# A change to a kernel

A Trainium2 kernel in raw Bass. Each change is traced through the code before it is run; then its result is given, and at the end why.

## The inputs

From the reference program:

~~~python
kernel_name = 'mk_early_fusion_embed_d2_tok_img768_r4_28ceae'
~~~

The reference program's inputs, by name, type and shape:

~~~text
x: float32 [32, 3, 96, 96]
x_txt: int32 [32, 128]
mask_BS_i2_0: int32 [32, 128]
L0_tok_W_repr: float32 [5, 3]
L0_tok_b_repr: float32 [5]
L0_tok_W_proj: float32 [5, 192, 256]
L0_tok_b_proj: float32 [5, 192]
L0_txt_token_table: float32 [8000, 192]
L0_txt_segm_table: float32 [3, 192]
L0_attn_Wqkv: float32 [576, 192]
L0_attn_Wproj: float32 [192, 192]
L0_attn_Wv: float32 [16, 256]
L0_attn_bv: float32 [16]
L0_ffn_gate_weight: float32 [8, 192]
L0_ffn_w1: float32 [8, 192, 768]
L0_ffn_b1: float32 [8, 768]
L0_ffn_w2: float32 [8, 768, 192]
L0_ffn_b2: float32 [8, 192]
L1_attn_Wq: float32 [192, 192]
L1_attn_bq: float32 [192]
L1_attn_Wk: float32 [192, 192]
L1_attn_bk: float32 [192]
L1_attn_Wv: float32 [192, 192]
L1_attn_bv: float32 [192]
L1_attn_Wo: float32 [192, 192]
L1_attn_bo: float32 [192]
L1_attn_rel_emb: float32 [65, 16]
L1_ffn_gate_w: float32 [8, 192]
L1_ffn_gate_b: float32 [8]
L1_ffn_W1: float32 [8, 192, 192]
L1_ffn_B1: float32 [8, 192]
L1_ffn_W3: float32 [8, 192, 192]
L1_ffn_B3: float32 [8, 192]
L1_ffn_W2: float32 [8, 96, 192]
L1_ffn_B2: float32 [8, 192]
L1_ffn_Ws1: float32 [192, 192]
L1_ffn_Bs1: float32 [192]
L1_ffn_Ws3: float32 [192, 192]
L1_ffn_Bs3: float32 [192]
L1_ffn_Ws2: float32 [96, 192]
L1_ffn_Bs2: float32 [192]
~~~

## The kernel

This version passes the check below. Parts that the changes do not touch are left out, as marked.

~~~python
from contextlib import ExitStack
import numpy as np
import concourse.bass as bass
from concourse import mybir
# ... lines 5 to 10 stand in the diff
B = 32
NI = 36
NT = 128
T = NI + NT
S = B * T
D = 192
G = 2
GF = D // G
NH = 12
HG = NH // G
HS = D // NH
EPS = 1e-5
SCALE = 0.25
TR = 84
T0 = (0, 80)
# ... lines 26 to 31 left out
def staged(eng, main, parts):
# ... lines 33 to 44 left out
    with eng.Fori(1, B // 2 - 1) as pair:
# ... lines 46 to 59 left out
def rows_of(h, b, j, n):
    return h[bass.ds(b * T + T0[j], n), :]
@stage
def build_attention0(nc, h_in, h_out, c):
    with ExitStack() as ctx:
        def sb(name, shape):
            return ctx.enter_context(nc.sbuf_tensor("a0_" + name, shape, F32))
        def ps(name, shape):
            return ctx.enter_context(nc.psum_tensor("a0_" + name, shape, F32))
        def sem(name):
            return nc.alloc_semaphore(name="a0_" + name)
# ... lines 71 to 83 left out
        half = sb("half", [TR, 2])
# ... lines 85 to 130 left out
        p_c = p_q[0:GF, 0, 0:G * T].rearrange("p (g t) -> p g t", g=G)
# ... lines 132 to 180 left out
        def _(sp):
            sp.wait_ge(cleared, 1)
            for dst, src in consts:
                sp.dma_start(dst, src).then_inc(const_in, 16)
# ... lines 185 to 201 left out
        def _(pool):
# ... lines 203 to 206 left out
            nc.gpsimd.memset(half[:], -0.5).then_inc(cleared, 1)
# ... lines 208 to 212 left out
            def root(b, p):
# ... lines 214 to 217 left out
                nc.gpsimd.tensor_tensor(rstd[:], var_eps[:], half[:], ALU.pow).then_inc(rstd_ready, 1)
                pool.wait_ge(rstd_ready, b + 1)
                nc.gpsimd.tensor_tensor(shift[:], minus[:], rstd[:], ALU.mult).then_inc(shift_ready, 1)
            def sums(b, tail, sets, summed, diag):
                nc.gpsimd.tensor_tensor(sets[:, :, 0:10], tail[:, :, 15:160:16], one[:], ALU.mult).then_inc(summed, 1)
                pool.wait_ge(summed, 4 * b + 1)
                nc.gpsimd.tensor_tensor(sets[:, :, 10:15], sets[:, :, 0:10:2], sets[:, :, 1:10:2], ALU.add
                                        ).then_inc(summed, 1)
                pool.wait_ge(summed, 4 * b + 2)
                nc.gpsimd.tensor_tensor(sets[:, :, 15:17], sets[:, :, 10:14:2], sets[:, :, 11:14:2], ALU.add
                                        ).then_inc(summed, 1)
                pool.wait_ge(summed, 4 * b + 3)
                nc.gpsimd.tensor_tensor(sets[:, :, 17:18], sets[:, :, 15:16], sets[:, :, 16:17], ALU.add
                                        ).then_inc(summed, 1)
                pool.wait_ge(summed, 4 * b + 4)
# ... lines 233 to 249 left out
        def _(dve):
            dve.wait_ge(const_in, 16 * len(consts))
            dve.wait_ge(cleared, 8)
            def statistics(b, p):
# ... lines 254 to 257 left out
                nc.vector.tensor_copy(carrier[:], half[:, 0:1])
                for j in range(2):
                    nc.vector.bn_aggr(mean_var[:, j, :], stats[:, j, :]).then_inc(aggr, 1)
            def scan(src, tail, scanned):
                for g in range(G):
                    nc.vector.tensor_tensor_scan(tail[:, g, :], reset[:], src[:, g, :], 0.0, ALU.mult, ALU.add
# ... lines 264 to 285 left out
            def shift_logits(b, p):
                dve.wait_ge(lg_scaled, 2 * b + 2)
                nc.vector.tensor_reduce(lmax[:], lg[:], AX, ALU.max).then_inc(lmax_ready, 1)
# ... lines 289 to 291 left out
            def sum_weights(b, p):
                dve.wait_ge(exp_done, b + 1)
                nc.vector.reduce_sum(lsum[:], ex[:], AX).then_inc(lsum_ready, 1)
# ... lines 295 to 301 left out
            def context(b, p):
# ... lines 303 to 306 left out
                nc.vector.tensor_tensor(ct[:], tail_part[:], p_c, ALU.add).then_inc(ct_ready, 1)
# ... lines 308 to 370 left out
        def _(pe):
# ... lines 372 to 394 left out
            def heads_out(b, p, r):
                g, odd = ROUNDS[r]
                wait_reuse(pe, outer_ready, NRD * b + r)
                for a in range(3):
                    for m in range(NM):
                        rows = slice(32 * m, 32 * m + 32)
                        src = qkv[p][rows, 2 + g, :] if a < 2 else qkv[p][rows, 4 + g, :]
# ... lines 402 to 493 left out
def build_attention1(nc, h_in, h_out, c, slots):
    with ExitStack() as ctx:
        def sb(name, shape):
            return ctx.enter_context(nc.sbuf_tensor("a1_" + name, shape, F32))
        def ps(name, shape):
            return ctx.enter_context(nc.psum_tensor("a1_" + name, shape, F32))
        def sem(name):
            return nc.alloc_semaphore(name="a1_" + name)
# ... lines 502 to 517 left out
        half = sb("half", [TR, 2])
# ... lines 519 to 546 left out
        p_c = ps("p_c", [128, 512])
# ... lines 548 to 593 left out
        def _(sp):
            for dst, src in consts:
                sp.dma_start(dst, src).then_inc(const_in, 16)
# ... lines 597 to 610 left out
            def clear(b, p):
                sp.dma_start(slots[bass.ds(b * PAD, PAD), :], c["pad"][bass.ds(b * PAD, PAD), :]).then_inc(slots_cleared, 16)
# ... lines 613 to 616 left out
        def _(pool):
            nc.gpsimd.memset(half[:], -0.5).then_inc(cleared, 1)
# ... lines 619 to 626 left out
            def root(b, p):
# ... lines 628 to 630 left out
                nc.gpsimd.tensor_tensor(rstd[:], var_eps[:], half[:], ALU.pow).then_inc(rstd_ready, 1)
# ... lines 632 to 653 left out
        def _(dve):
# ... lines 655 to 661 left out
            nc.vector.memset(p_c[:, NQUAD * TP:512], 1.0).then_inc(prepared, 1)
# ... lines 663 to 704 left out
            def main(b, p, place):
                for k in range(NGR):
# ... lines 707 to 709 left out
                    nc.vector.tensor_reduce(ntop[0:rows, QG * k:QG * k + n],
                                            p_s[0:rows, k % 2, 0:n * T].rearrange("p (i t) -> p i t", i=n),
                                            AX, ALU.max, negate=True).then_inc(ntop_ready, 1)
                    place((k, 1))
            def turn_sums(b, p):
                dve.wait_ge(context_done, b + 1)
                nc.vector.transpose(sums_t[:].rearrange("p a b -> p (a b)"), p_c[:]).then_inc(sums_turned, 1)
# ... lines 717 to 783 left out
        def _(pe):
# ... lines 785 to 864 left out
            def context(b, p):
# ... lines 866 to 869 left out
                for quad in range(NQUAD):
                    for j in range(2):
                        for i in range(HQ):
                            h = HQ * quad + i
                            mm = nc.tensor.matmul(
                                p_c[32 * i:32 * i + 32, quad * TP:(quad + 1) * TP], v_one[p][0:TOWN[j], j, h, :],
# ... lines 876 to 894 left out
NTILE = S // 128
CH = 4
NCH = NTILE // CH
E0 = 8
H0 = 768
M0 = H0 // 128
KEPT = 2 * S
# ... lines 902 to 904 left out
NCHK = -(-(KEPT + 8 * (PC - 1) - PC + 1) // PC)
# ... lines 906 to 909 left out
def in_pairs(eng, step):
    for p in range(2):
        step(p, p)
    with eng.Fori(1, NTILE // 2) as pair:
        for p in range(2):
            step(pair * 2 + p, p)
    step(NTILE - 1, 0)
@stage
def build_norm(nc, pre, h_in, ident_in, gate_in, t, order, more):
    with ExitStack() as ctx:
        def sb(name, shape):
            return ctx.enter_context(nc.sbuf_tensor(pre + name, shape, F32))
        def sem(name):
            return nc.alloc_semaphore(name=pre + name)
# ... lines 924 to 929 left out
        pairs = [range(i, min(i + 2, NTILE)) for i in range(0, NTILE, 2)]
# ... lines 931 to 936 left out
        half = sb("half", [128, NTILE])
# ... lines 938 to 940 left out
        loaded = sem("loaded")
        more_in = sem("more_in")
        h_loaded = [sem(f"h_loaded{k}") for k in range(len(groups))]
        half_ready = sem("half_ready")
# ... lines 945 to 955 left out
        def _(sp):
            for k, tiles in enumerate(groups):
                part = slice(tiles[0], tiles[-1] + 1)
                sp.dma_start(h[:, part, :], h_in.rearrange(order, p=128)[:, part, :]).then_inc(h_loaded[k], 16)
                if k == 0:
                    sp.dma_start(ident[:], ident_in).then_inc(loaded, 16)
                    sp.dma_start(wg[:], gate_in).then_inc(loaded, 16)
            for dst, src in more:
                sp.dma_start(dst, src).then_inc(more_in, 16)
# ... lines 965 to 967 left out
        def _(pool):
            nc.gpsimd.memset(half[:], -0.5).then_inc(half_ready, 1)
            pool.wait_ge(half_ready, 1)
            for k, tiles in enumerate(groups):
                part = slice(tiles[0], tiles[-1] + 1)
                pool.wait_ge(var_ready, k + 1)
                nc.gpsimd.tensor_tensor(rstd[:, part], var[:, part], half[:, part], ALU.pow).then_inc(rstd_ready, 1)
        @block.vector
        def _(dve):
# ... lines 977 to 1002 left out
            for k, tiles in enumerate(groups):
# ... lines 1004 to 1008 left out
            for b, tiles in enumerate(banks):
# ... lines 1010 to 1013 left out
        def _(act):
            for n, pair in enumerate(pairs):
# ... lines 1016 to 1020 left out
        def _(pe):
            pe.wait_ge(loaded, 32)
            def turn(n):
                pe.wait_ge(xn_ready, pairs[n][-1] + 1)
                wait_reuse(pe, xt_copied, n - 1)
                w = 128 * len(pairs[n])
                for k, i in enumerate(pairs[n]):
# ... lines 1028 to 1041 left out
            for n, pair in enumerate(pairs):
# ... lines 1043 to 1046 left out
def expert_softmax(nc, dve, vec, at, exp_done, logits, shifted, stat, n):
    wide = [128, NTILE, n]
    nc.vector.tensor_reduce(stat[:], logits[:], AX, ALU.max).then_inc(vec, 1)
    dve.wait_ge(vec, at + 1)
    nc.vector.tensor_tensor(shifted[:], logits[:], stat[:].unsqueeze(2).broadcast_to(wide), ALU.subtract
                            ).then_inc(vec, 1)
    dve.wait_ge(exp_done, 1)
    nc.vector.reduce_sum(stat[:], shifted[:], AX).then_inc(vec, 1)
    dve.wait_ge(vec, at + 3)
    nc.vector.reciprocal(stat[:], stat[:]).then_inc(vec, 1)
    dve.wait_ge(vec, at + 4)
    nc.vector.tensor_tensor(logits[:], shifted[:], stat[:].unsqueeze(2).broadcast_to(wide), ALU.mult
                            ).then_inc(vec, 1)
    dve.wait_ge(vec, at + 5)
    return at + 5
@stage
def build_gate0(nc, c, t):
    with ExitStack() as ctx:
        def sb(name, shape, dt=F32):
# ... lines 1066 to 1089 stand in the diff
        p_r = ctx.enter_context(nc.psum_tensor("g0_p_r", [128, 512], F32))
        p_t = ctx.enter_context(nc.psum_tensor("g0_p_t", [128, 512], F32))
        loaded = sem("loaded")
        cleared = sem("cleared")
        vec = sem("vec")
        shift_done = sem("shift_done")
        exp_done = sem("exp_done")
# ... lines 1097 to 1112 stand in the diff
            act.wait_ge(vec, 2)
# ... lines 1114 to 1146 stand in the diff
                                         ALU.mult, ALU.add).then_inc(vec, 1)
            dve.wait_ge(vec, at + 5)
            nc.vector.tensor_tensor(before[:], before[:], tie_rank[:], ALU.subtract).then_inc(vec, 1)
            dve.wait_ge(vec, at + 6)
            nc.vector.tensor_tensor(tie_rank[:], p_r[:, 0:E0 * NTILE], before[:], ALU.add).then_inc(vec, 1)
            dve.wait_ge(vec, at + 7)
            nc.vector.scalar_tensor_tensor(before[:], tie_rank[:], room[:], ties[:].rearrange("p e t -> p (e t)"),
                                           ALU.is_lt, ALU.mult).then_inc(vec, 1)
            dve.wait_ge(vec, at + 8)
            nc.vector.tensor_tensor(above[:], above[:], before[:].rearrange("p (e t) -> p e t", e=E0), ALU.add
                                    ).then_inc(vec, 1)
            dve.wait_ge(vec, at + 9)
            nc.vector.tensor_tensor(gate[:], score[:].rearrange("p e t -> p t e"),
# ... lines 1160 to 1171 stand in the diff
@stage
def build_gate1(nc, c, t):
    with ExitStack() as ctx:
        def sb(name, shape, dt=F32):
            return ctx.enter_context(nc.sbuf_tensor("g1_" + name, shape, dt))
        def sem(name):
            return nc.alloc_semaphore(name="g1_" + name)
        E, GR, ET, FAR_OFF = E1 - 1, (E1 - 1) // 2, (E1 - 1) * NTILE, 65536.0
        logits, sel, slot, rows, late = t["logits"], t["sel"], t["slot"], t["rows"], t["late"]
        prob = logits[:].rearrange("p t e -> p e t")
        shifted = sb("shifted", [128, NTILE, E])
        stat = sb("stat", [128, NTILE])
        bias = sb("bias", [128, E])
        biased = sb("biased", [128, NTILE, E])
        group = sb("group", [128, NTILE, GR])
# ... lines 1187 to 1195 left out
        lower = sb("lower", [128, 128])
# ... lines 1197 to 1199 left out
        ones = sb("ones", [128, 128])
        tot = sb("tot", [128, ET])
        before = sb("before", [128, E, NTILE])
# ... lines 1203 to 1208 left out
        low = sb("low", [128, E, NTILE])
        high = sb("high", [128, E, NTILE])
# ... lines 1211 to 1216 left out
        loaded = sem("loaded")
# ... lines 1218 to 1220 left out
        counted = sem("counted")
        vec = sem("vec")
# ... lines 1223 to 1225 left out
        def _(sp):
            sp.dma_start(bias[:], c["gate_b"].broadcast_to([128, E])).then_inc(loaded, 16)
            sp.dma_start(earlier[:], c["earlier"]).then_inc(loaded, 16)
            sp.dma_start(number[:], c["number"].broadcast_to([128, E])).then_inc(loaded, 16)
            for dst, src in ((lower[:], c["lower"]), (iota[:], c["iota"]), (starts[:], c["starts"]),
                             (dest[:], c["dest"])):
                sp.dma_start(dst, src).then_inc(table_in, 16)
        @block.gpsimd
        def _(pool):
            nc.gpsimd.memset(ones[:], 1.0).then_inc(ones_ready, 1)
        @block.tensor
        def _(pe):
# ... lines 1238 to 1241 left out
            nc.tensor.matmul(p_t[:, 0:ET], ones[:], flat, start=True, stop=True)
            nc.tensor.matmul(p_r[:, 0:ET], lower[:], flat, start=True, stop=True).then_inc(counted, 1)
# ... lines 1244 to 1248 left out
        def _(dve):
# ... lines 1250 to 1257 left out
            def ranks(x, n, out):
                a = better[:].rearrange("p t i j -> p t (i j)")[:, :, 0:n * n].rearrange("p t (i j) -> p t i j", i=n)
                q = equal[:].rearrange("p t i j -> p t (i j)")[:, :, 0:n * n].rearrange("p t (i j) -> p t i j", i=n)
                for i in range(n):
                    mine = x[:, :, i:i + 1].broadcast_to([128, NTILE, n])
                    nc.vector.tensor_tensor(a[:, :, i, :], x, mine, ALU.is_gt).then_inc(vec, 1)
                    nc.vector.tensor_tensor(q[:, :, i, :], x, mine, ALU.is_equal).then_inc(vec, 1)
# ... lines 1265 to 1273 left out
                link(nc.vector.reduce_sum(out, a, AX))
            dve.wait_ge(loaded, 48)
# ... lines 1276 to 1280 left out
            link(nc.vector.tensor_scalar(out_of_group[:], out_of_group[:], 2.0, -1e30, ALU.is_ge, ALU.mult))
            for i in range(2):
                link(nc.vector.tensor_tensor(biased[:, :, i:E:2], biased[:, :, i:E:2], out_of_group[:], ALU.add))
            for k in range(2):
                link(nc.vector.tensor_reduce(top[:], biased[:], AX, ALU.max))
                link(nc.vector.tensor_tensor(at_top[:], biased[:], top[:].unsqueeze(2).broadcast_to([128, NTILE, E]),
                                             ALU.is_equal))
                link(nc.vector.tensor_tensor(at_top[:], at_top[:], number[:].unsqueeze(1)
                                             .broadcast_to([128, NTILE, E]), ALU.mult))
                link(nc.vector.tensor_reduce(lowest[:], at_top[:], AX, ALU.min))
                link(nc.vector.tensor_tensor(hot[k][:], at_top[:], lowest[:].unsqueeze(2)
                                             .broadcast_to([128, NTILE, E]), ALU.is_equal))
# ... lines 1293 to 1299 left out
            dve.wait_ge(counted, 1)
            side(nc.vector.reduce_sum(cnt[:], p_t[:, 0:ET].rearrange("p (e t) -> p e t", e=E), AX))
            link(nc.vector.tensor_copy(tot[:], p_t[:, 0:ET]))
            flat = before[:].rearrange("p e t -> p (e t)")
            side(nc.vector.tensor_tensor(above[:], cnt[:].unsqueeze(2).broadcast_to([128, E, NTILE]),
                                         starts[:].unsqueeze(1).broadcast_to([128, E, NTILE]), ALU.is_gt))
            link(nc.vector.tensor_tensor_scan(flat, ones[:, 0:1].broadcast_to([128, ET]), tot[:], 0.0,
                                              ALU.mult, ALU.add))
            side(nc.vector.reduce_sum(n_ch[:], above[:], AX))
            link(nc.vector.tensor_tensor(flat, flat, tot[:], ALU.subtract))
            side(nc.vector.tensor_tensor_scan(end_ch[:], ones[:, 0:E], n_ch[:], 0.0, ALU.mult, ALU.add))
            link(nc.vector.tensor_tensor(pos[:], p_r[:, 0:ET].rearrange("p (e t) -> p e t", e=E), before[:], ALU.add))
            link(nc.vector.tensor_tensor(base[:], end_ch[:], n_ch[:], ALU.subtract))
            side(nc.vector.tensor_tensor(over[:], iota[:, 0:NCH1].unsqueeze(2).broadcast_to([128, NCH1, E - 1]),
                                         end_ch[:, 0:E - 1].unsqueeze(1).broadcast_to([128, NCH1, E - 1]), ALU.is_ge))
            link(nc.vector.scalar_tensor_tensor(base[:], base[:], 128.0, before[:, :, 0], ALU.mult, ALU.subtract))
            link(nc.vector.tensor_tensor(pos[:], pos[:], base[:].unsqueeze(2).broadcast_to([128, E, NTILE]), ALU.add))
            side(nc.vector.scalar_tensor_tensor(low[:], pos[:], -FAR_OFF, sel[:], ALU.add, ALU.mult))
            link(nc.vector.tensor_tensor(high[:], pos[:], sel[:], ALU.mult))
            side(nc.vector.tensor_reduce(first[:], low[:].rearrange("p e t -> p t e"), AX, ALU.min))
            link(nc.vector.tensor_reduce(last[:], high[:].rearrange("p e t -> p t e"), AX, ALU.max))
            side(nc.vector.tensor_scalar(slot[:, 0, :], first[:], FAR_OFF, None, ALU.add))
            side(nc.vector.tensor_copy(slot[:, 1, :], last[:]))
            side(nc.vector.tensor_tensor(low[:], low[:], first[:].unsqueeze(1).broadcast_to([128, E, NTILE]),
                                         ALU.is_equal))
            link(nc.vector.tensor_tensor(high[:], high[:], last[:].unsqueeze(1).broadcast_to([128, E, NTILE]),
                                         ALU.is_equal))
            side(nc.vector.tensor_tensor(low[:], low[:], prob, ALU.mult))
            link(nc.vector.tensor_tensor(high[:], high[:], prob, ALU.mult))
            side(nc.vector.reduce_sum(rows[:, :, D], low[:].rearrange("p e t -> p t e"), AX))
            side(nc.vector.reduce_sum(late[:, :, 0], high[:].rearrange("p e t -> p t e"), AX))
            side(nc.vector.tensor_copy(rows[:, :, D + 1], dest[:, 0, :]))
            side(nc.vector.tensor_copy(late[:, :, 1], dest[:, 1, :]))
            link(nc.vector.reduce_sum(chunk_f[:], over[:], AX))
            link(nc.vector.tensor_copy(t["expert"][:], chunk_f[:]))
@stage
def build_dispatch(nc, pre, w2_rows, picks, c, t, h_out, rows):
    with ExitStack() as ctx:
        def sb(name, shape, dt=F32):
            return ctx.enter_context(nc.sbuf_tensor(pre + name, shape, dt))
        def sem(name):
            return nc.alloc_semaphore(name=pre + name)
        E, ET = 8, 8 * NTILE
        gate, table, chosen = t["gate"], t["table"], t["chosen"]
        lower = sb("lower", [128, 128])
        iota = sb("iota", [128, 128])
        part = sb("part", [128, 2])
        dummy = sb("dummy", [128, SLOTS])
        starts = sb("starts", [128, MAX_CH])
        ones = sb("ones", [128, 128])
# ... lines 1350 to 1352 left out
        before = sb("before", [128, E, NTILE])
# ... lines 1354 to 1364 left out
        this = sb("this", [128, E, NTILE])
# ... lines 1366 to 1377 left out
        loaded = sem("loaded")
        cleared = sem("cleared")
        stored = sem("stored")
        vec = sem("vec")
        sel_ready = sem("sel_ready")
        counted = sem("counted")
# ... lines 1384 to 1387 left out
        consts = [(lower[:], c["lower"]), (iota[:], c["iota"]), (part[:], c["part"]), (dummy[:], c["dummy"]),
# ... lines 1389 to 1391 left out
        def _(sp):
            for dst, src in consts:
                sp.dma_start(dst, src).then_inc(loaded, 16)
# ... lines 1395 to 1403 left out
        def _(pool):
            nc.gpsimd.memset(ones[:], 1.0).then_inc(cleared, 1)
            nc.gpsimd.memset(zeros[:], 0.0).then_inc(cleared, 1)
        @block.vector
        def _(dve):
# ... lines 1409 to 1413 left out
            nc.vector.tensor_scalar(sel[:], gate[:, :, 0:E].rearrange("p t e -> p e t"), 0.0, None, ALU.is_gt
                                    ).then_inc(sel_ready, 1)
            dve.wait_ge(loaded, 16 * len(consts))
            dve.wait_ge(cleared, 2)
            dve.wait_ge(counted, 1)
            link(nc.vector.tensor_copy(tot[:], p_t[:, 0:ET]))
            flat = before[:].rearrange("p e t -> p (e t)")
            link(nc.vector.tensor_tensor_scan(flat, ones[:, 0:1].broadcast_to([128, ET]), tot[:], 0.0,
                                              ALU.mult, ALU.add))
            link(nc.vector.tensor_tensor(flat, flat, tot[:], ALU.subtract))
            link(nc.vector.reduce_sum(cnt[:], tot[:].rearrange("p (e t) -> p e t", e=E), AX))
            link(nc.vector.tensor_tensor(above[:], cnt[:].unsqueeze(2).broadcast_to([128, E, MAX_CH]),
                                         starts[:].unsqueeze(1).broadcast_to([128, E, MAX_CH]), ALU.is_gt))
            link(nc.vector.reduce_sum(n_ch[:], above[:], AX))
            link(nc.vector.tensor_tensor_scan(end_ch[:], ones[:, 0:E], n_ch[:], 0.0, ALU.mult, ALU.add))
            link(nc.vector.tensor_tensor(base[:], end_ch[:], n_ch[:], ALU.subtract))
            link(nc.vector.scalar_tensor_tensor(base[:], base[:], float(PC), before[:, :, 0], ALU.mult, ALU.subtract))
# ... lines 1431 to 1440 left out
            else:
# ... lines 1442 to 1445 left out
                for k in range(picks):
                    link(nc.vector.scalar_tensor_tensor(this[:], earlier[:], float(k), sel[:], ALU.is_equal, ALU.mult))
                    link(nc.vector.tensor_tensor(term[:], this[:], lo_all[:], ALU.mult))
                    link(nc.vector.reduce_sum(lo[:, :, k], term[:].rearrange("p e t -> p t e"), AX))
# ... lines 1450 to 1459 left out
            def step(i, p):
                wait_reuse(dve, listed, i - 1)
                for hot, x, n, ready in ((hi_hot, hi, SLOTS, hi_ready), (lo_hot, lo, 128, lo_ready)):
                    nc.vector.tensor_tensor(
                        hot[p][:], iota[:, 0:n].unsqueeze(1).broadcast_to([128, picks, n]),
                        x[:, bass.ds(i, 1), :].rearrange("p a e -> p (a e)").unsqueeze(2).broadcast_to([128, picks, n]),
                        ALU.is_equal).then_inc(ready, 1)
# ... lines 1467 to 1476 left out
        def _(act):
            act.wait_ge(loaded, 16 * len(consts))
            def step(i, p):
# ... lines 1480 to 1487 left out
        def _(pe):
            pe.wait_ge(loaded, 16 * len(consts))
# ... lines 1490 to 1493 left out
            nc.tensor.matmul(p_t[:, 0:ET], ones[:], flat, start=True, stop=True).then_inc(counted, 1)
            def step(i, p):
# ... lines 1496 to 1516 left out
def build_sparse0(nc, c, t, rows, h_out):
    with ExitStack() as ctx:
        def sb(name, shape, dt=F32):
            return ctx.enter_context(nc.sbuf_tensor("s0_" + name, shape, dt))
        def sem(name):
            return nc.alloc_semaphore(name="s0_" + name)
# ... lines 1523 to 1561 left out
        def _(pool):
# ... lines 1563 to 1581 left out
            def step(i, s):
# ... lines 1583 to 1598 left out
        def _(dve):
# ... lines 1600 to 1606 left out
            def step(i, s):
# ... lines 1608 to 1614 left out
                nc.vector.reduce_sum(gate_s[s][:], picked[:], AX).then_inc(gate_ready, 1)
# ... lines 1616 to 1637 left out
        def _(act):
            def step(i, s):
# ... lines 1640 to 1648 left out
        def _(pe):
# ... lines 1650 to 1678 left out
            def step(i, s):
# ... lines 1680 to 1692 left out
def build_shared(nc, c, t, slots):
    with ExitStack() as ctx:
        def sb(name, shape):
            return ctx.enter_context(nc.sbuf_tensor("sh_" + name, shape, F32))
        def sem(name):
            return nc.alloc_semaphore(name="sh_" + name)
# ... lines 1699 to 1731 left out
        def _(sp):
            for dst, src in ((w13[:], c["shared_w13"]), (w2[:], c["shared_w2"]), (b13[:], c["shared_b13"])):
                sp.dma_start(dst, src).then_inc(w_in, 16)
# ... lines 1735 to 1748 left out
        def _(act):
            act.wait_ge(w_in, 48)
            def step(i, n):
# ... lines 1752 to 1763 left out
        def _(dve):
            dve.wait_ge(w_in, 48)
            def step(i, n):
# ... lines 1767 to 1821 left out
def build_sparse1(nc, c, t, slots, picked, h_out):
    with ExitStack() as ctx:
        def sb(name, shape, dt=F32):
            return ctx.enter_context(nc.sbuf_tensor("s1_" + name, shape, dt))
        def sem(name):
            return nc.alloc_semaphore(name="s1_" + name)
# ... lines 1828 to 1852 left out
        kept = sem("kept")
# ... lines 1854 to 1874 left out
        summed = [sem(f"summed{i}") for i in range(len(parts))]
# ... lines 1876 to 1878 left out
        def _(sp):
            for ch in range(NPAIR):
                if ch >= NX:
                    sp.wait_ge(turned, ch - NX + 1)
                    sp.wait_ge(kept, 2 * (ch - NX) + 2)
# ... lines 1884 to 1892 left out
            for i, part in enumerate(parts):
                sp.wait_ge(summed[i], 1)
# ... lines 1895 to 1898 left out
        def _(pool):
# ... lines 1900 to 1904 left out
            for ch in range(NPAIR):
                pool.wait_ge(y_ready, ch + 1)
                pool.wait_ge(kept, 2 * ch + 2)
# ... lines 1908 to 1911 left out
            for n, i in enumerate(by_pool):
# ... lines 1913 to 1917 left out
                nc.gpsimd.tensor_tensor(h[:, part, :], h[:, part, :], back[1][:, part, :], ALU.add
                                        ).then_inc(summed[i], 1)
        @block.vector
        def _(dve):
            def keep(ch):
                dve.wait_ge(x_in[ch % NX], 16 * (ch // NX) + 16)
                nc.vector.tensor_copy(gate[:, ch, :], x[ch % NX][:, :, D]).then_inc(kept, 1)
                nc.vector.tensor_copy(dest[:, ch, :], x[ch % NX][:, :, D + 1]).then_inc(kept, 1)
# ... lines 1926 to 1945 left out
            for n, i in enumerate(by_dve):
# ... lines 1947 to 1951 left out
                nc.vector.tensor_tensor(h[:, part, :], h[:, part, :], back[1][:, part, :], ALU.add
                                        ).then_inc(summed[i], 1)
        @block.scalar
        def _(act):
# ... lines 1956 to 1959 left out
            def scale(ch):
                act.wait_ge(second_done, ch + 1)
                act.wait_ge(kept, 2 * ch + 2)
# ... lines 1963 to 1989 left out
        def _(pe):
# ... lines 1991 to 2018 left out
            def second(ch):
                pe.wait_ge(hid_copied, ch + 1)
                wait_reuse(pe, y_ready, ch - 1)
                for a in range(2):
                    mm = nc.tensor.matmul(p_y[:, ch % 2, a * D:(a + 1) * D], hid_t[ch % 2][:, a, :],
                                          w2[:, bass.ds(owner[ch, a] * D, D)], start=True, stop=True)
# ... lines 2025 to 2037 left out
def build_moe0(nc, h_in, h_out, c):
    rows = nc.dram_tensor("rows0", (S + 256, D + E0), F32, kind="Internal").ap()
    with ExitStack() as ctx:
        def sb(name, shape, dt=F32):
            return ctx.enter_context(nc.sbuf_tensor(f"f0_{name}", shape, dt))
        t = {"ident": sb("ident", [128, 128]), "table": sb("table", [128, NCHK, 4], I32),
             "chosen": sb("chosen", [128, NCHK, 8])}
        with ExitStack() as routing:
            def sb(name, shape):
                return routing.enter_context(nc.sbuf_tensor(f"f0_{name}", shape, F32))
            t.update(h=sb("h", [128, NTILE, D]), turned_logits=sb("turned_logits", [128, NTILE, 32]),
                     xt=sb("xt", [GF, G, S]), rows=sb("rows", [128, NTILE, D + E0]))
            t["gate"] = t["rows"][:, :, D:D + E0]
            t["logits"] = t["turned_logits"][:, :, 0:E0]
            build_norm(nc, "n0_", h_in, c["ident"], c["gate_w"], t, "(t p) f -> p t f", [])
            build_gate0(nc, c, t)
            build_dispatch(nc, "d0_", 128, E0, c, t, h_out, rows)
        build_sparse0(nc, c, t, rows, h_out)
def build_moe1(nc, h_in, h_out, c, slots):
    E = E1 - 1
    picked = nc.dram_tensor("picked", (2 * S + NCH1 * 128, D), F32, kind="Internal").ap()
    with ExitStack() as ctx:
        def sb(name, shape, dt=F32):
            return ctx.enter_context(nc.sbuf_tensor(f"f1_{name}", shape, dt))
        t = {"ident": sb("ident", [128, 128]), "expert": sb("expert", [128, NCH1], I32),
             "w13": sb("w13", [GF + 1, G, E * 4 * I1]), "w2": sb("w2", [I1 + 1, E * D]),
             "h": sb("h", [128, NTILE, D])}
        with ExitStack() as routing:
            def sb(name, shape, dt=F32):
                return routing.enter_context(nc.sbuf_tensor(f"f1_{name}", shape, dt))
            t.update(xt=sb("xt", [GF, G, S]), turned_logits=sb("turned_logits", [128, NTILE, 32]),
                     rows=sb("rows", [128, NTILE, D + 2]), sel=sb("sel", [128, E, NTILE]),
                     slot=sb("slot", [128, 2, NTILE], I32), late=sb("late", [128, NTILE, 2]))
# ... lines 2071 to 2089 left out
def build_embed(nc, h_out, c, token_table):
    with ExitStack() as ctx:
        def sb(name, shape, dt=F32):
            return ctx.enter_context(nc.sbuf_tensor("em_" + name, shape, dt))
        def sem(name):
            return nc.alloc_semaphore(name="em_" + name)
# ... lines 2096 to 2100 left out
        ones = sb("ones", [128, 128])
        mixed = sb("mixed", [128, CIN + 1, 2, D])
        pos = sb("pos", [NT, D])
        ids = [sb(f"ids{k}", [NT, B], I32) for k in range(2)]
        below = [sb(f"below{k}", [NT, B]) for k in range(2)]
        row = [sb(f"row{k}", [NT, B], I32) for k in range(2)]
# ... lines 2107 to 2132 left out
        def _(sp):
            for k in range(2):
                sp.dma_start(ids[k][:], c["ids"][k]).then_inc(ids_in, 16)
            for dst, src in ((wp[:], c["wp"]), (w_repr[:], c["w_repr"].broadcast_to([128, CIN * R])),
                             (b_repr[:], c["b_repr"].broadcast_to([128, R])), (b_proj[:], c["b_proj"])):
                sp.dma_start(dst, src).then_inc(w_in, 16)
# ... lines 2139 to 2149 left out
        def _(pool):
            nc.gpsimd.memset(ones[:], 1.0).then_inc(ones_ready, 1)
            pool.wait_ge(rows_ready, 2)
            for b in range(B):
                nc.gpsimd.indirect_dma_start(
                    tok[:, b, :], None, token_table[:, :], bass.IndirectOffsetOnAxis(ap=row[0][:, b:b + 1], axis=0)
                ).then_inc(gathered[b // TB], 16)
        @block.vector
        def _(dve):
            dve.wait_ge(ids_in, 32)
            for k, n in enumerate((VOCAB, NSEG)):
                nc.vector.tensor_scalar(below[k][:], ids[k][:], 0.0, float(n), ALU.is_lt, ALU.mult
# ... lines 2162 to 2166 left out
            for k, n in enumerate((VOCAB, NSEG)):
                nc.vector.tensor_scalar(row[k][:], below[k][:], 0.0, float(n - 1), ALU.max, ALU.min
# ... lines 2169 to 2185 left out
            for k in range(NSEG):
                nc.vector.tensor_scalar(is_seg[:, k, :], row[1][:], float(k), None, ALU.is_equal
# ... lines 2188 to 2200 left out
        def _(pe):
# ... lines 2202 to 2205 left out
            for i, (b0, nb) in enumerate(IT):
# ... lines 2207 to 2212 left out
                for k in range(2):
                    nc.tensor.matmul(out, ones[:, 0:nb * NI], mixed[:, CIN, k, :], start=False, stop=False)
                nc.tensor.matmul(out, ones[0:R, 0:nb * NI], b_proj[:], start=False, stop=True
                                 ).then_inc(image_done, 1)
        @block.scalar
        def _(act):
            for i, (b0, nb) in enumerate(IT):
# ... lines 2220 to 2239 left out
def by_groups(w):
    return np.ascontiguousarray(w.reshape(G, GF, -1).transpose(1, 0, 2))
def layout(x):
# ... lines 2243 to 2245 left out
    f = np.arange(GF)
    head_mask = (f[:, None] // HS == np.arange(HG)).astype(f32)
    side = x["x"].shape[-1] // 16
    pix = x["x"].reshape(B, CIN, side, 16, side, 16).transpose(1, 3, 5, 0, 2, 4)
    c["em_pix"] = pix.reshape(KI, 128, B * NI)
    c["em_wp"] = x["L0_tok_W_proj"].reshape(R, D, 2, 128).transpose(3, 2, 0, 1)
    c["em_w_repr"] = x["L0_tok_W_repr"].T.reshape(1, CIN * R)
# ... lines 2253 to 2256 left out
    c["em_segm_table"] = x["L0_txt_segm_table"].reshape(1, NSEG * D)
    even = (np.arange(D) // 2 * 2).astype(f32) / f32(D)
    angle = np.arange(NT, dtype=f32)[:, None] / np.power(f32(10000.0), even)[None, :]
    c["em_pos"] = np.where(np.arange(D) % 2 == 0, np.sin(angle), np.cos(angle)).astype(f32)
# ... lines 2261 to 2263 left out
    c["a0_wv"] = np.ascontiguousarray(x["L0_attn_Wv"].T.reshape(2, 128, HS).transpose(1, 0, 2))
    c["a0_bv"] = np.tile(x["L0_attn_bv"], HG)[:, None]
    col = np.arange(128)
# ... lines 2267 to 2272 left out
    c["a0_reset"] = np.broadcast_to((np.arange(T) % LMIN != 0).astype(f32), (GF, T))
# ... lines 2274 to 2276 left out
    c["a0_tail_rows"] = tail_rows.reshape(NG, GF)
    tok = np.arange(TR)[:, None, None] + np.array(T0)[None, :, None]
    last = np.array([r for _, r in SETS] + [-1])
    c["a0_set_mask"] = np.where(tok >= last, 0, -1e30).astype(f32)
    c["a1_ident"] = ident
    def in_quads(w):
        return np.concatenate([w, np.zeros((w.shape[0], 256 - D), f32)], axis=1).reshape(-1, 2, 128)
    c["a1_wqk"] = by_groups(np.stack([in_quads(x["L1_attn_Wq"]), in_quads(x["L1_attn_Wk"])], axis=1)
                            ).reshape(GF, G, 4, 128)
    c["a1_wv"] = by_groups(x["L1_attn_Wv"])
    wo = np.zeros((NQUAD, HQ, 2, HS, D), f32)
    wo[:, :, 0] = x["L1_attn_Wo"].reshape(NQUAD, HQ, HS, D)
    c["a1_wo"] = wo.reshape(NQUAD, 128, D).transpose(1, 0, 2)
    c["a1_bq"] = in_quads(x["L1_attn_bq"][None])[0].T
    c["a1_bk"] = in_quads(x["L1_attn_bk"][None])[0].T
    rel_emb = x["L1_attn_rel_emb"]
    ends = np.stack([rel_emb[0], rel_emb[-1]])
    c["a1_far_k"] = in_quads(np.tile(ends, (1, NH))).transpose(2, 1, 0)
    c["a1_far_q"] = np.tile(ends, (1, 8)).T
    c["a1_bv"] = x["L1_attn_bv"][None]
    c["a1_bo"] = x["L1_attn_bo"][None]
    c["a1_spread"] = (col[:, None, None] == np.arange(8)[None, :, None] * HS + col[None, None, :] % HS).astype(f32)
    c["a1_query_mask"] = (col[:, None] // HS == np.arange(TP) % QB).astype(f32)
    c["a1_head_mask"] = (col[:, None] // HS % HQ == np.arange(HQ)).astype(f32)
    far = rel_emb.shape[0] // 2
    offset = np.arange(QB)[:, None] - (np.arange(REL_W) - (REL_W - T))
# ... lines 2303 to 2311 stand in the diff
    b1 = x["L0_ffn_b1"].reshape(E0, M0, 128).transpose(0, 2, 1).reshape(E0 * 128, M0)
    c["f0_w2"] = np.concatenate([w2, b1, np.repeat(x["L0_ffn_b2"], 128, axis=0)], axis=1)
    slot_tile = np.arange(SLOTS)
    for f in ("f0_", "f1_"):
        c[f + "lower"] = np.triu(np.ones((128, 128), f32), 1)
        c[f + "iota"] = np.broadcast_to(np.arange(128, dtype=f32), (128, 128))
    c["f0_part"] = (col[:, None] + np.arange(2)).astype(f32)
    c["f0_dummy"] = (S + slot_tile % 2 * 128 + col[:, None]).astype(f32)
    c["f0_starts"] = np.broadcast_to(np.arange(MAX_CH, dtype=f32) * PC, (128, MAX_CH))
    c["f1_starts"] = np.broadcast_to(np.arange(NTILE, dtype=f32) * 128, (128, NTILE))
    c["f1_dest"] = (np.arange(2)[None, :, None] * S + col[:, None, None] * NTILE + np.arange(NTILE)).astype(f32)
    pad = np.zeros((B * PAD, D + 2), f32)
    pad[:, D + 1] = 2 * S + np.arange(B * PAD)
    c["a1_pad"] = pad
    w1, w3, w2, b1, b3, b2 = (np.concatenate([x["L1_ffn_" + a], x["L1_ffn_" + s][None]])
# ... lines 2327 to 2332 left out
    c["f1_earlier"] = np.broadcast_to(np.tril(np.ones((n // 2, n // 2), f32), -1), (128, n // 2, n // 2))
    c["f1_number"] = (np.arange(n) - n).astype(f32)[None]
    w = np.stack([w1, w3]).reshape(2, E1, G, GF, I1, 2)
    w13 = w.transpose(1, 3, 2, 0, 5, 4).reshape(E1, GF, G * 4 * I1)
    b13 = np.stack([b1, b3]).reshape(2, E1, I1, 2).transpose(1, 2, 0, 3).reshape(E1, I1, 4)
    w2 = np.concatenate([w2, b2[:, None, :]], axis=1)
    moving = np.zeros((GF + 1, G, n, 4 * I1), f32)
    moving[0:GF] = w13[:n].reshape(n, GF, G, 4 * I1).transpose(1, 2, 0, 3)
    moving[GF, G - 1] = b13[:n].transpose(0, 2, 1).reshape(n, 4 * I1)
    c["f1_w13"] = moving
    c["f1_w2"] = w2[:n].transpose(1, 0, 2)
    c["f1_shared_w13"] = w13[n].reshape(GF, G, 4, I1)
# ... lines 2345 to 2347 left out
def kernel(**inputs):
# ... lines 2349 to 2358 left out
    return r.results[0]["out"].reshape(B, T, D)
~~~

## The check

Each version is built for the chip and then run in the instruction-level simulator with its race detector on. The run must end, and the outputs must be finite and agree with the reference within bounds. A version can fail by a data race, a semaphore race, a deadlock, NaN or inf, wrong values, a read of memory that it has not written, or a refusal by the build. The simulator fills memory that was never written with NaN and refuses most reads of bytes that still belong to an earlier tile.

## Change 1, to the kernel above

~~~diff
--- before.py
+++ after.py
@@ -5,6 +5,7 @@
 F32 = mybir.dt.float32
 I32 = mybir.dt.int32
 BF16 = mybir.dt.bfloat16
+U16 = mybir.dt.uint16
 ALU = mybir.AluOpType
 ACT = mybir.ActivationFunctionType
 AX = mybir.AxisListType.X
@@ -1066,24 +1067,29 @@
             return ctx.enter_context(nc.sbuf_tensor("g0_" + name, shape, dt))
         def sem(name):
             return nc.alloc_semaphore(name="g0_" + name)
-        NP = 15
+        passes = [(0, 2 ** b, 2 ** w - 1) for b, w in ((10, 4), (6, 4), (3, 3), (0, 3))]
+        passes += [(1, 2 ** b, 15) for b in (12, 8, 4, 0)]
         logits, gate = t["logits"], t["gate"]
         shifted = sb("shifted", [128, NTILE, E0])
         stat = sb("stat", [128, NTILE])
         score = sb("score", [128, E0, NTILE])
         above = sb("above", [128, E0, NTILE])
-        tested = [sb(f"tested{v}", [128, E0, NTILE]) for v in range(3)]
+        high = sb("high", [128, E0 * NTILE], U16)
+        low = sb("low", [128, E0 * NTILE], U16)
+        low_kept = sb("low_kept", [128, E0 * NTILE], U16)
+        tested = [sb(f"tested{v}", [128, E0 * NTILE], U16) for v in range(16)]
         ties = sb("ties", [128, E0, NTILE])
         tie_rank = sb("tie_rank", [128, E0 * NTILE])
         before = sb("before", [128, E0 * NTILE])
         room = sb("room", [128, 1])
-        count = sb("count", [128, 3])
-        bits = sb("bits", [128, 3 * NP], I32)
-        bits_f = sb("bits_f", [128, 3 * NP])
-        fits = sb("fits", [128, 3])
+        count = sb("count", [128, 16])
+        grid = sb("grid", [128, 15])
+        fits = sb("fits", [128, 15])
+        passed = sb("passed", [128, 1])
+        half = [sb(f"half{v}", [128, 1]) for v in range(2)]
+        tried = sb("tried", [128, 15])
+        needed = sb("needed", [128, 1])
         found = sb("found", [128, 1], I32)
-        tried = sb("tried", [128, 3], I32)
-        kept = sb("kept", [128, 1], I32)
         ones = sb("ones", [128, 128])
         lower = sb("lower", [128, 128])
         p_c = ctx.enter_context(nc.psum_tensor("g0_p_c", [128, 512], F32))
@@ -1097,16 +1103,16 @@
         tried_ready = sem("tried_ready")
         counted = sem("counted")
         summed = sem("summed")
-        fits_ready = sem("fits_ready")
-        kept_ready = sem("kept_ready")
+        passed_ready = sem("passed_ready")
+        half_ready = sem("half_ready")
+        cut_ready = sem("cut_ready")
         found_ready = sem("found_ready")
         masks_ready = sem("masks_ready")
         ranks_done = sem("ranks_done")
         block = ctx.enter_context(nc.Block())
         @block.sync
         def _(sp):
-            for dst, src in ((bits[:], c["bits"]), (bits_f[:], c["bits_f"]), (ones[:], c["ones"]),
-                             (lower[:], c["lower"])):
+            for dst, src in ((grid[:], c["grid"]), (ones[:], c["ones"]), (lower[:], c["lower"])):
                 sp.dma_start(dst, src).then_inc(loaded, 16)
         @block.scalar
         def _(act):
@@ -1114,33 +1120,53 @@
             nc.scalar.activation(shifted[:], shifted[:], ACT.Exp).then_inc(exp_done, 1)
         @block.vector
         def _(dve):
-            dve.wait_ge(loaded, 64)
+            dve.wait_ge(loaded, 48)
             at = expert_softmax(nc, dve, vec, 0, exp_done, logits, shifted, stat, E0)
             nc.vector.tensor_copy(score[:], logits[:].rearrange("p t e -> p e t")).then_inc(vec, 1)
-            nc.vector.memset(found[:], 0).then_inc(vec, 1)
+            for v in range(2):
+                nc.vector.memset(half[v][:], 0.0)
+            nc.vector.memset(needed[:], float(KEPT)).then_inc(vec, 1)
             dve.wait_ge(vec, at + 2)
-            with dve.Fori(0, NP) as i:
-                nc.vector.tensor_tensor(tried[:], found[:].broadcast_to([128, 3]), bits[:, bass.ds(i * 3, 3)],
-                                        ALU.bitwise_or).then_inc(tried_ready, 1)
+            halves = score[:].rearrange("p e t -> p (e t)").bitcast(U16).rearrange("p (n v) -> p n v", v=2)
+            nc.vector.tensor_copy(high[:], halves[:, :, 1]).then_inc(cut_ready, 1)
+            nc.vector.tensor_copy(low[:], halves[:, :, 0]).then_inc(cut_ready, 1)
+            dve.wait_ge(cut_ready, 2)
+            for i, (part, step, n) in enumerate(passes):
+                if i > 0:
+                    dve.wait_ge(half_ready, i)
+                if i > 0 and passes[i - 1][0] != part:
+                    nc.vector.tensor_scalar(tested[15][:], high[:], half[0][:], 0.0, ALU.is_gt, ALU.add,
+                                            accum_out=count[:, 15:16]).then_inc(cut_ready, 1)
+                    nc.vector.scalar_tensor_tensor(low_kept[:], high[:], half[0][:], low[:], ALU.is_equal, ALU.mult
+                                                   ).then_inc(cut_ready, 1)
+                    dve.wait_ge(cut_ready, 4)
+                nc.vector.tensor_scalar(tried[:, 0:n], grid[:, 0:n], float(step), half[part][:], ALU.mult, ALU.add
+                                        ).then_inc(tried_ready, 1)
                 dve.wait_ge(tried_ready, i + 1)
-                for v in range(3):
-                    n = nc.vector.tensor_scalar(tested[v][:], score[:], tried[:, v:v + 1].bitcast(F32), 0.0, ALU.is_ge,
-                                                ALU.add, accum_out=count[:, v:v + 1])
-                n.then_inc(counted, 1)
+                for v in range(n):
+                    m = nc.vector.tensor_scalar(tested[v][:], (high, low_kept)[part][:], tried[:, v:v + 1], 0.0,
+                                                ALU.is_ge, ALU.add, accum_out=count[:, v:v + 1])
+                m.then_inc(counted, 1)
                 dve.wait_ge(summed, i + 1)
-                nc.vector.scalar_tensor_tensor(fits[:], p_c[:, 0:3], float(KEPT), bits_f[:, bass.ds(i * 3, 3)],
-                                               ALU.is_ge, ALU.mult).then_inc(fits_ready, 1)
-                dve.wait_ge(fits_ready, i + 1)
-                nc.vector.tensor_reduce(kept[:], fits[:], AX, ALU.max).then_inc(kept_ready, 1)
-                dve.wait_ge(kept_ready, i + 1)
-                nc.vector.tensor_tensor(found[:], found[:], kept[:], ALU.bitwise_or).then_inc(found_ready, 1)
-                dve.wait_ge(found_ready, i + 1)
+                if i > 0 and passes[i - 1][0] != part:
+                    nc.vector.tensor_scalar(needed[:], p_c[:, 15:16], -1.0, float(KEPT), ALU.mult, ALU.add
+                                            ).then_inc(cut_ready, 1)
+                    dve.wait_ge(cut_ready, 5)
+                nc.vector.tensor_scalar(fits[:, 0:n], p_c[:, 0:n], needed[:], 0.0, ALU.is_ge, ALU.add,
+                                        accum_out=passed[:]).then_inc(passed_ready, 1)
+                dve.wait_ge(passed_ready, i + 1)
+                nc.vector.scalar_tensor_tensor(half[part][:], passed[:], float(step), half[part][:], ALU.mult, ALU.add
+                                               ).then_inc(half_ready, 1)
+            dve.wait_ge(half_ready, len(passes))
+            for v in range(2):
+                nc.vector.tensor_copy(found[:].bitcast(U16)[:, 1 - v:2 - v], half[v][:]).then_inc(found_ready, 1)
+            dve.wait_ge(found_ready, 2)
             nc.vector.tensor_scalar(above[:], score[:], found[:].bitcast(F32), 0.0, ALU.is_gt, ALU.add,
                                     accum_out=count[:, 0:1]).then_inc(masks_ready, 1)
             nc.vector.tensor_scalar(ties[:], score[:], found[:].bitcast(F32), None, ALU.is_equal
                                     ).then_inc(masks_ready, 1)
             dve.wait_ge(ranks_done, 1)
-            nc.vector.tensor_scalar(room[:], p_c[:, 3:4], -1.0, float(KEPT), ALU.mult, ALU.add).then_inc(vec, 1)
+            nc.vector.tensor_scalar(room[:], p_c[:, 16:17], -1.0, float(KEPT), ALU.mult, ALU.add).then_inc(vec, 1)
             nc.vector.tensor_copy(tie_rank[:], p_t[:, 0:E0 * NTILE]).then_inc(vec, 1)
             dve.wait_ge(vec, at + 4)
             nc.vector.tensor_tensor_scan(before[:], ones[:, 0:1].broadcast_to([128, E0 * NTILE]), tie_rank[:], 0.0,
@@ -1160,12 +1186,14 @@
                                     above[:].rearrange("p e t -> p t e"), ALU.mult).then_inc(vec, 1)
         @block.tensor
         def _(pe):
-            pe.wait_ge(loaded, 64)
-            with pe.Fori(0, NP) as i:
+            pe.wait_ge(loaded, 48)
+            for i, (part, step, n) in enumerate(passes):
                 pe.wait_ge(counted, i + 1)
-                nc.tensor.matmul(p_c[:, 0:3], ones[:], count[:], start=True, stop=True).then_inc(summed, 1)
+                if i > 0 and passes[i - 1][0] != part:
+                    nc.tensor.matmul(p_c[:, 15:16], ones[:], count[:, 15:16], start=True, stop=True)
+                nc.tensor.matmul(p_c[:, 0:n], ones[:], count[:, 0:n], start=True, stop=True).then_inc(summed, 1)
             pe.wait_ge(masks_ready, 2)
-            nc.tensor.matmul(p_c[:, 3:4], ones[:], count[:, 0:1], start=True, stop=True)
+            nc.tensor.matmul(p_c[:, 16:17], ones[:], count[:, 0:1], start=True, stop=True)
             flat = ties[:].rearrange("p e t -> p (e t)")
             nc.tensor.matmul(p_r[:, 0:E0 * NTILE], lower[:], flat, start=True, stop=True)
             nc.tensor.matmul(p_t[:, 0:E0 * NTILE], ones[:], flat, start=True, stop=True).then_inc(ranks_done, 1)
@@ -2303,9 +2331,7 @@
     c["a1_rel"] = rel_emb[np.clip(offset, -far, far) + far].transpose(0, 2, 1).reshape(128, REL_W)
     c["f0_ident"] = ident
     c["f0_gate_w"] = by_groups(np.pad(x["L0_ffn_gate_weight"].T, ((0, 0), (0, 24))))
-    pairs = (4 ** np.arange(14, -1, -1)[:, None] * np.arange(1, 4)).reshape(-1)
-    c["f0_bits"] = np.broadcast_to(pairs.astype(np.int32), (128, len(pairs)))
-    c["f0_bits_f"] = np.broadcast_to(pairs.astype(f32), (128, len(pairs)))
+    c["f0_grid"] = np.broadcast_to(np.arange(1, 16).astype(f32), (128, 15))
     c["f0_ones"] = np.ones((128, 128), f32)
     c["f0_w1"] = x["L0_ffn_w1"].reshape(E0, G, GF, H0).transpose(0, 2, 1, 3).reshape(E0 * GF, G * H0)
     w2 = x["L0_ffn_w2"].reshape(E0, M0, 128, D).transpose(0, 2, 1, 3).reshape(E0 * 128, M0 * D)
~~~

### Trace

1. The diff, hunk by hunk.
   - Hunk 1 adds `U16`.
   - Hunk 2 replaces `NP = 15` by the list `passes`. It adds `high`, `low`, `low_kept` and 16 `tested` buffers, all U16. It widens `count` to 16 columns and `fits` and `tried` to 15, adds `grid`, `passed`, `half` and `needed`, and removes `bits`, `bits_f` and `kept`.
   - Hunk 3 swaps `fits_ready`/`kept_ready` for `passed_ready`, `half_ready` and `cut_ready`. Three constants are loaded instead of four.
   - Hunk 4 rewrites the Vector search as eight unrolled passes over 16-bit halves. The kept count moves to `p_c[:, 16:17]`.
   - Hunk 5 rewrites the matching matmuls: `p_c` columns 0:n, 15 and 16.
   - Hunk 6 replaces the host constants by `f0_grid`, [128, 15] of 1..15.

2. Constants. The sync block issues `grid`, `ones` and `lower`, so `loaded` ends at 48. Both `dve.wait_ge(loaded, 48)` and `pe.wait_ge(loaded, 48)` ask for the full total, so no partial DMA count can satisfy them early. `c["grid"]` pairs with `f0_grid` as `c["ones"]` pairs with `f0_ones`. The prefix stripping is in omitted lines.

3. `vec` counts. `expert_softmax` returns `at` = 5. The copy to `score` makes 6, the two `half` memsets carry no increment, and the memset of `needed` makes 7. `dve.wait_ge(vec, at + 2)` waits for 7. Are the `half` memsets covered by it? They stand before the `needed` memset on the same queue. The Trainium skill's PSUM page describes a strict FIFO, and its VectorE page says that a held next op starts only when the pipe empties, but warns that the drain alone does not make a read-after-write safe. Here a completion semaphore of a later op is awaited, and in a strict FIFO a later op does not finish before its predecessors. Later, `room` makes 8 and `tie_rank` 9, and `at + 4` is 9. The scan makes 10 = `at + 5`. The chain holds.

4. Splitting the words. S = 32*164 = 5248 and NTILE = 41, so `score` has 328 fp32 per partition. The `U16` bitcast gives 656, and the rearrange gives [128, 328, 2]. On little-endian words, index 1 is the high half. `tensor_copy` from U16 to U16 is exact even through fp32, since 65535 < 2^24. The innermost step is 2, starting 2 bytes in, and a 2-byte operand needs only a multiple of 2. Both copies read `score` after `vec` 7. They raise `cut_ready` to 2, which is awaited before pass 0. A size-changing bitcast is new to the printed code. Its shape arithmetic is consistent, but the builder's own rule is not visible.

5. Radix coverage. The passes are (0,1024,15), (0,64,15), (0,8,7), (0,1,7), then (1,4096,15), (1,256,15), (1,16,15), (1,1,15). High bits covered: 10-13, 6-9, 3-5, 0-2, so 14 bits, at most 16383. Can a score exceed that? A softmax value is at most about 1.0, whose high half is 0x3F80 = 16256, and the sign is 0. The low half covers 16 bits in four nibbles, at most 65535. Complete.

6. Pass 0. `tried` = grid*1024 + 0, `tried_ready` 1 is awaited. Fifteen tests write `tested[0..14]` and `count[:, 0:15]`; only the last raises `counted` to 1. PE waits for 1, multiplies by `ones` and raises `summed` to 1. Every column of `count[:, 0:15]` was written on the same FIFO by the incrementing op or by an earlier one. Then `fits` compares `p_c[:, 0:15]` with `needed` = 10496, and `passed` holds how many thresholds hold. Counts fall as thresholds rise, so the number passed is the digit. `passed_ready` 1 is awaited, then `half[0] += passed*1024` raises `half_ready` to 1. Pass 1 starts with `dve.wait_ge(half_ready, 1)`.

7. Middle trip, i = 3. n = 7, step = 1. The matmul writes `p_c[:, 0:7]` and `fits` reads the same 7 columns, so stale columns 7..14 are not read. PE cannot overwrite `p_c` before that read: it needs `counted` 5, raised only after `passed_ready` 4 and `half_ready` 4. In the other direction, tests of pass 4 write `count` only after `summed` 4, when the matmul has finished reading it.

8. Switch, i = 4. `half_ready` 4 is awaited, so `half[0]` is final. The `is_gt` op writes `tested[15]` and `count[:, 15:16]`, making `cut_ready` 3. `low_kept = (high == half[0]) * low` makes 4, which is awaited before any test reads it. n = 15 uses columns 0..14, so column 15 survives. PE, after `counted` 5, writes `p_c[:, 15:16]` and then `p_c[:, 0:15]` with the increment. Does the second `start=True` destroy column 15? The Trainium skill's PSUM page states that `first_mm` clears bits, not data. Matmuls also complete in program order, so `summed` 5 covers both. `needed = 10496 - p_c[:, 15]` makes `cut_ready` 5, awaited before `fits`. PE does not touch the bank meanwhile.

9. Do zeroed entries of `low_kept` falsify the count? The smallest threshold in any low pass is 1 (grid 1, step 1, `half[1]` 0), and 0 >= 1 is false. A true low half of 0 is also not counted, which is right for thresholds >= 1; with no pass the digit stays 0. `needed` is at least 1, because the count strictly above the chosen high value is below 10496. The combined threshold is the greatest word with at least 10496 scores at or above it, as the earlier bitwise search found.

10. Last trip, i = 7. `counted` 8, `summed` 8, `passed_ready` 8, `half_ready` 8; `dve.wait_ge(half_ready, len(passes))` asks for 8. `found` gets `half[0]` in U16 element 1 and `half[1]` in element 0, so all four bytes are written although its memset is gone. `found_ready` 2 is awaited before the `F32` bitcast reads. Integers up to 65535 convert exactly.

11. Final masks. `count[:, 0:1]` is rewritten after `summed` 8. `masks_ready` 2 gates the matmul into `p_c[:, 16:17]`, a column inside the 512-wide bank. `room` reads it after `ranks_done`, which sits on the last of three in-order matmuls. `fits_ready` and `kept_ready` disappear together with their waits.

12. Legality. Vector reads one PSUM tensor per instruction, and PSUM takes no U16 write. Pointer scalars are fp32; each instruction has at most one. `accum_out` stays fp32 while the main output becomes U16. Would a low-precision check object? The Trainium skill only says accumulator reads reject int32, and neither `count` nor `passed` is int32. The written 0/1 values and sums up to 328 are exact. The builder's check itself is not visible, so some risk stays.

13. Space. `tested` goes from 3*1312 to 16*656 bytes, and the three halves add 1968, about 8.5 KB more. The printed routing buffers `h`, `xt`, `rows` and `turned_logits` take 111520 bytes and this stage's own roughly 22 KB, well under 208 KiB.

14. Weighing. No ordering, value or coverage fault survives. The riskiest new access is PE's column 15 result, read for `needed`; `dve.wait_ge(summed, i + 1)` at i = 4 closes it. What remains is builder acceptance of the narrowing bitcasts and the U16 output with an fp32 accumulator. The forecast is a pass.

Verdict before the run: it passes the check (chance of passing: 87 in 100).

### Result

The version passed the check. It also gave the right result on a Trainium2 chip.

## Why change 1 passed

A near version failed with a data race:

~~~text
RaceCondition: Single-core race (core 0)
READ(g0_half0) without proper synchronization with prior op WRITE(g0_half0) which is DVE instruction #1049, but this READ is only synchronized with DVE instructions through #1048.
Prior Instruction I-2990 : DVE TensorScalarPtr wait:S[g0_passed_ready]>=4 out=[dt.float32@g0_half0_set:[[1, 128], [1, 1]]] in=[dt.float32@g0_passed_set:[[1, 128], [1, 1]], 1, dt.float32@g0_half0_set:[[1, 128], [1, 1]]] op0=AluOpType.mult reverse0=False op1=AluOpType.add reverse1=False apply_transpose=False is_tensor_scalar_addr=False is_scalar_tensor_tensor=True is_tensor_tensor_scan=False negate_second_output=False  update:S[g0_half_ready]++1
[cut]
~~~

From that version to this one:

~~~diff
--- before.py
+++ after.py
@@ -1133,4 +1133,6 @@
             dve.wait_ge(cut_ready, 2)
             for i, (part, step, n) in enumerate(passes):
+                if i > 0:
+                    dve.wait_ge(half_ready, i)
                 if i > 0 and passes[i - 1][0] != part:
                     nc.vector.tensor_scalar(tested[15][:], high[:], half[0][:], 0.0, ALU.is_gt, ALU.add,
@@ -1139,6 +1141,4 @@
                                                    ).then_inc(cut_ready, 1)
                     dve.wait_ge(cut_ready, 4)
-                if i > 0:
-                    dve.wait_ge(half_ready, i)
                 nc.vector.tensor_scalar(tried[:, 0:n], grid[:, 0:n], float(step), half[part][:], ALU.mult, ALU.add
                                         ).then_inc(tried_ready, 1)
~~~

The easiest place to break is the move from high to low halves at `i = 4`. The first instruction there reads `half[0][:]` as a per-partition scalar, and the last instruction of pass 3 has just written it. `dve.wait_ge(half_ready, i)` now stands above that block. It needs the fourth `half_ready` increment, which comes from exactly that write, so both the count above and `low_kept` see the final high value.

The near version had this wait below the block. Its message names the write as I-2990, DVE #1049, with `wait:S[g0_passed_ready]>=4` and the `g0_half_ready` update: pass 3's accumulation. The read was synchronised only through #1048. The printed part of the message does not name the reader; it is likely the `tensor_scalar` into `tested[15]`. `dve.wait_ge(cut_ready, 4)` came after both reads.

The rule comes from the message and from the Trainium skill's VectorE page: order on one Vector queue does not make a read-after-write safe. That page reports a `[P,1]` result used as the next op's scalar as stale on trn2. The near version on a chip: not run.

Elsewhere in the search, `tried_ready`, `counted`, `summed`, `cut_ready`, `passed_ready` and `found_ready` close the other hand-offs.

The trace in hindsight. The forecast was right. Step 8 decided it with "`half_ready` 4 is awaited, so `half[0]` is final", which is the exact ordering the near version lacked; step 14 then ranked the column 15 result as the riskiest access instead. The recount agrees: `half_ready` 4 before the switch, `cut_ready` 3, 4 and 5, `counted` and `summed` 8 at the end, a reach of 16383 against 16256, and 8528 bytes of growth from the U16 buffers. Step 2 rested on left-out prefix handling, and steps 4 and 12 left open whether the builder takes the narrowing bitcasts and a U16 output with an fp32 accumulator. The pass settles those doubts.

To carry over. When an unrolled Vector loop gains a block that runs only at a phase switch, check that the wait for the previous pass's last write stands above the block's first read, not just above the loop's regular read.
